# A change to a kernel

A Trainium2 kernel in raw Bass. Each change is traced through the code before it is run; then its result is given, and at the end why.

## The inputs

From the reference program:

~~~python
kernel_name = 'mk_flamingo_gated_d2_seqx_r8_b286d2'
~~~

The reference program's inputs, by name, type and shape:

~~~text
x: float32 [4, 256, 128]
ctx_512: float32 [4, 512, 64]
g_xattn: float32 [2]
g_ffn: float32 [2]
L0_xattn_Wk: float32 [128, 128]
L0_xattn_bk: float32 [128]
L0_xattn_Wq: float32 [128, 128]
L0_xattn_bq: float32 [128]
L0_xattn_Wv: float32 [128, 128]
L0_xattn_bv: float32 [128]
L0_xattn_Wck: float32 [64, 128]
L0_xattn_bck: float32 [128]
L0_xattn_Wcq: float32 [128, 128]
L0_xattn_bcq: float32 [128]
L0_xattn_Wcv: float32 [64, 128]
L0_xattn_bcv: float32 [128]
L0_xattn_Wp: float32 [128, 128]
L0_xattn_bp: float32 [128]
L0_ffn_gate_w: float32 [8, 128]
L0_ffn_wi_gate: float32 [8, 512, 128]
L0_ffn_wi_up: float32 [8, 512, 128]
L0_ffn_wo: float32 [8, 128, 512]
L1_xattn_Wq: float32 [128, 128]
L1_xattn_bq: float32 [128]
L1_xattn_Wk: float32 [64, 128]
L1_xattn_bk: float32 [128]
L1_xattn_Wv: float32 [64, 128]
L1_xattn_bv: float32 [128]
L1_ffn_Wg: float32 [8, 128]
L1_ffn_bg: float32 [8]
L1_ffn_w1: float32 [8, 256, 128]
L1_ffn_w2: float32 [8, 128, 128]
~~~

## The kernel

This version passes the check below. Parts that the changes do not touch are left out, as marked.

~~~python
from contextlib import ExitStack
import concourse.bass as bass
from concourse import mybir
F32 = mybir.dt.float32
BF16 = mybir.dt.bfloat16
U32 = mybir.dt.uint32
ALU = mybir.AluOpType
ACT = mybir.ActivationFunctionType
AX = mybir.AxisListType
P = 128
BANK = 512
EPS = 1e-5
# ... lines 13 to 17 left out
def flamingo_gated_kernel(nc, a, out):
    B, S, D = a["x"].shape
# ... lines 20 to 23 left out
    NT = B * S // P
    QT = S // P
    NC = B * SC // P
    CT = SC // P
    TOK = B * S
    E = a["L0_ffn_gate_w"].shape[0]
# ... lines 30 to 47 left out
    with ctx:
        def sb(name, shape, dt=F32):
            return ctx.enter_context(nc.sbuf_tensor(name, shape, dt))
        def sem(name):
            return ctx.enter_context(nc.semaphore(name))
        x_sb = sb("x_sb", [P, NT, D])
# ... lines 54 to 74 left out
        tanh_g = sb("tanh_g", [P, 4])
# ... lines 76 to 92 left out
        h_t = sb("h_t", [P, TOK])
# ... lines 94 to 101 left out
        N_P_PARTS = P_BATCHES * 3 * XW // (2 * BANK)
        N_P_MORE = NPT - 2 * (2 * XW // BANK) - N_P_PARTS
        p_more = sb("p_more", [P, N_P_MORE * BANK])
        p_slots = [x.rearrange("p (s n) -> p s n", n=BANK)[:, i, :]
                   for x, m in ((qk[:, :, :].rearrange("p s n -> p (s n)"), 2 * XW // BANK),
                                (qk_r[:, :, :].rearrange("p s n -> p (s n)"), 2 * XW // BANK),
                                (p_more[:, :], N_P_MORE),
                                (parts[:, 0:P_BATCHES].rearrange("p b c n -> p (b c n)")[:, 0:N_P_PARTS * 2 * BANK]
                                 .bitcast(F32), N_P_PARTS)) for i in range(m)]
        ot_sb = sb("ot_sb", [P, BANK])
# ... lines 112 to 118 left out
        y_sb, y_t = h_sb, h_t
        x1_sb = sb("x1_sb", [P, NT, D])
        c_sb = x1_sb[:, :, :].rearrange("p t (u d) -> p (t u) d", d=DC)
# ... lines 122 to 130 left out
        comb = sb("comb", [P, NT, E])
        def q_place(first, n):
            return qcat[:, :].rearrange("p a b n -> p (a b n)").bitcast(F32)[:, first:first + n]
        def k_place(slot, first, n):
            return kcat[:, slot].rearrange("p b n -> p (b n)").bitcast(F32)[:, first:first + n]
# ... lines 136 to 156 left out
        back_at = sb("back_at", [P, E, 3], U32)
        spare = parts[:, :, :, :].rearrange("p b c n -> p (b c n)").bitcast(F32)
        xs = spare[:, 0:E * 3 * (D + 1)].rearrange("p (e t d) -> p e t d", e=E, t=3)
        raw1_f = spare[:, E * 3 * (D + 1):E * 3 * (D + 1) + N_SPARE * EW]
        def raw_f(e):
            return k_place(e // 2, e % 2 * EW, EW) if e < E - N_SPARE else raw1_f[:, (e - E + N_SPARE) * EW:(e - E + N_SPARE + 1) * EW]
        def w_t_f(e):
            return k_place(3, e * EW, EW) if e < 2 else raw_f(e - 2)
        raw = [raw_f(e).rearrange("p (m n d) -> p m n d", m=3, n=NF0) for e in range(E)]
        w_t = [w_t_f(e).rearrange("p (m f) -> p m f", m=3) for e in range(E)]
        hh = q_place(0, 2 * NF0 * SLOTS).rearrange("p (s f k) -> p s f k", s=2, f=NF0)
        hh1 = q_place(0, 2 * BANK).rearrange("p (s k) -> p s k", s=2)
        xs_t = p_more[:, 0:2 * SLOTS].rearrange("p (s k) -> p s k", s=2)
        AFTER_HH = 2 * NF0 * SLOTS
        eo = q_place(AFTER_HH, 2 * 3 * D).rearrange("p (s t d) -> p s t d", s=2, t=3)
        got = sb("got", [P, 2, NT, D])
# ... lines 173 to 179 stand in the diff
        w1_t = k_place(0, 0, E * 3 * P).rearrange("p (e m f) -> p e m f", e=E, m=3)
        p1 = qk[:, :, 0:SC]
        p1_t = qk_r[:, :, 0:SC]
        s1_nmax = sb("s1_nmax", [P, NT])
        s1_sum = sb("s1_sum", [P, NT])
        s1_rec = sb("s1_rec", [P, NT])
        psum = ctx.enter_context(nc.psum_tensor("psum", [P, 8 * BANK], F32))
        def bank(i, n=1):
            return psum[:, i * BANK:(i + n) * BANK]
        in_x = [sem(f"in_x{i}") for i in range(2)]
        in_ctx = [sem(f"in_ctx{i}") for i in range(2)]
        in_wck = sem("in_wck")
        in_wq = sem("in_wq")
        in_w = sem("in_w")
        wide_in = sem("wide_in")
        in_late = sem("in_late")
# ... lines 196 to 214 left out
        split_in = sem("split_in")
        mrow_in = [sem(f"mrow_in{n}") for n in range(2 * B)]
        s2_full = sem("s2_full")
        p_in = sem("p_in")
        masked = sem("masked")
        pv_done = sem("pv_done")
        ot_in = sem("ot_in")
        o_full = sem("o_full")
        o_clear = sem("o_clear")
        y_tail = sem("y_tail")
        rec_in = sem("rec_in")
        y_in = sem("y_in")
        xb_in = sem("xb_in")
        yt_full = sem("yt_full")
        yt_in = sem("yt_in")
        gw_in = sem("gw_in")
# ... lines 231 to 237 stand in the diff
        lg_full = [sem(f"lg_full{i}") for i in range(2)]
        gap_in = [sem(f"gap_in{i}") for i in range(2)]
        e_gap_in = [sem(f"e_gap_in{i}") for i in range(2)]
        pick_in = sem("pick_in")
        zeroed = sem("zeroed")
        put_in = sem("put_in")
        back_in = sem("back_in")
        put_out = sem("put_out")
        xs_in = [sem(f"xs_in{e}") for e in range(E)]
        xt_full = sem("xt_full")
        xt_in = sem("xt_in")
        eo_out = [sem(f"eo_out{i}") for i in range(2)]
        got_in = [[sem(f"got_in{s}{k}") for k in range(2)] for s in range(2)]
        count_full = sem("count_full")
        raw_in = [sem(f"raw_in{e}") for e in range(E)]
        raw1_in = sem("raw1_in")
        tr_full = [sem(f"tr_full{i}") for i in range(2)]
        wt_in = [sem(f"wt_in{i}") for i in range(2)]
        gu_full = [sem(f"gu_full{i}") for i in range(2)]
        sg_in = [sem(f"sg_in{i}") for i in range(2)]
        hh_in = [sem(f"hh_in{i}") for i in range(2)]
        dn_full = [sem(f"dn_full{i}") for i in range(2)]
        dn_taken = [sem(f"dn_taken{i}") for i in range(2)]
# ... lines 261 to 270 left out
        stored = sem("stored")
# ... lines 272 to 276 left out
            def link(ins):
                count[0] += 1
                ins.then_inc(s, 1)
                eng.wait_ge(s, count[0])
# ... lines 281 to 316 left out
        turn_at = {u[1]: i for i, u in enumerate(pass1) if u[0] == "turn"}
        turn_at[NPART - 1] = len(pass1)
        split_after = {b: max(i for i, u in enumerate(pass1) if u[0] != "turn" and u[1] == b)
# ... lines 320 to 328 left out
        NHT = TOK // BANK
        TPH = BANK // P
# ... lines 331 to 340 left out
        TAKE_AT = 9
        N_ZERO = 2
        FAR = 1.0e6
        N_CONSTS = 13
        DOWN_AFTER = 1
        KV1_BANK = [2, 3, 4, 5] * 2
        N_IN_LATE = 10
        N_IN_WCK, N_IN_WQ, N_IN_W = 2, 6, 7
        UNITS1 = [(s, e) for s in range(NHT) for e in range(E)]
        CHOOSE_AFTER, WEIGH_AFTER = 2, 3
        HALF_AFTER = 1
        DN_BANK = [6, 7, 1, 0]
        W_BANK = [4, 5]
        HT_BANK, Q1_BANK = [0, 7], [4, 6]
        W1_BANK = [0, 1, 0, 1, 0, 5, 6, 5]
        LAST_DOWN = [6, 7, 1]
# ... lines 357 to 362 stand in the diff
        COUNT_BANK = [0, 7]
        GW_AT = 2 * P
        RSTD_AFTER, RSTD_PUT = 3 * H + 2 * QUAD - 1, 8
        def every(cat, b, r):
            return cat[r:P:GROUP, b]
        def lay_out_q(b):
            for r in range(NPROD):
                yield every(qcat, b, r), parts[:, b, Q_PART[r], 0:QW]
        def lay_out_k(b, first, end):
            for r in range(NPROD):
                yield every(kcat, b, r)[:, :, first:end], parts[:, b, K_PART[r], QW + first:QW + end]
        SPLIT_DVE = 2
        SPLIT_POOL = 1
        def wait_laid(eng, b):
            eng.wait_ge(cat_in[b], 16 * 2 * NPROD)
            if b == 0:
# ... lines 379 to 402 left out
        def _(sp):
            x_in, c_in = a["x"].rearrange("b (t p) d -> p (b t) d", p=P), a["ctx_512"].rearrange("b (t p) d -> p (b t) d", p=P)
            sp.dma_start(x_sb[:, 0:QT, :], x_in[:, 0:QT, :]).then_inc(in_x[0], 16)
            sp.dma_start(c_sb[:, 0:CT, :], c_in[:, 0:CT, :]).then_inc(in_ctx[0], 16)
            for w, name in ((w_q, "Wq"), (w_cq, "Wcq"), (w_k, "Wk")):
                sp.dma_start(w[:, :], a["L0_xattn_" + name]).then_inc(in_wq, 16)
            sp.dma_start(x_sb[:, QT:NT, :], x_in[:, QT:NT, :]).then_inc(in_x[1], 16)
            sp.dma_start(c_sb[:, CT:NC, :], c_in[:, CT:NC, :]).then_inc(in_ctx[1], 16)
            def pad(b):
                for r in (M_ROW, M_ROW + 1):
                    sp.dma_start(every(kcat, b, r), ones_b[:, :]).then_inc(pad_in[b], 16)
                    sp.dma_start(every(qcat, b, r), zeros[:, 0:QW // 2].bitcast(BF16)).then_inc(pad_in[b], 16)
            def lay_out_batch(b):
                sp.wait_ge(parts_in, b + 1)
                for q, k in zip(lay_out_q(b), lay_out_k(b, 0, KW)):
                    for dst, src in (q, k):
                        sp.dma_start(dst, src).then_inc(cat_in[b], 16)
            sp.wait_ge(zero_in, 2)
            pad(0)
            sp.wait_ge(early_in, 1)
            for dst, src in lay_out_k(0, S, KW):
                sp.dma_start(dst, src).then_inc(cat_in[0], 16)
            sp.wait_ge(early_in, 2)
            for dst, src in lay_out_q(0):
                sp.dma_start(dst, src).then_inc(cat_in[0], 16)
            sp.wait_ge(parts_in, 1)
            for dst, src in lay_out_k(0, 0, S):
                sp.dma_start(dst, src).then_inc(self_in, 16)
            count = [0]
            def load(dst, src):
                sp.dma_start(dst, src).then_inc(in_late, 16)
# ... lines 434 to 445 left out
            def load_experts(b):
                if b < 3:
                    sp.wait_ge(s2_full, 3 * H * (b + 1))
                for e in (2 * b, 2 * b + 1):
                    for m, w in enumerate(expert_weights(e)):
                        sp.dma_start(raw[e][:, m, :, :], w).then_inc(raw_in[e], 16)
# ... lines 452 to 455 left out
            for n in range(NPART):
                sp.wait_ge(s1_free, turn_at[n] + 1)
                for par in range(PAR):
# ... lines 459 to 461 left out
                    if n % 2 == 0 and par == 0:
                        sp.wait_ge(pad_in[n // 2], 16 * 4)
                    sp.dma_start(dst[:, PP * (n % 2):PP * (n % 2 + 1), :],
# ... lines 465 to 471 left out
                if n in (2, 3):
                    for rows, w in zero_rows[n - 2:n - 1]:
                        n_each = rows.shape[0] * rows.shape[1] // P // w
                        sp.dma_start(rows.rearrange("r d -> (r d)").rearrange("(p m w) -> p m w", p=P, w=w),
# ... lines 476 to 479 left out
            sp.wait_ge(pv_done, NG)
            load_experts(3)
            sp.wait_ge(put_out, 16 * 2 * NT)
            for e in range(E):
                first = e * SLOTS
                sp.dma_start(xs[:, e, 0:2, :], rows_in[first:first + 2 * P, :].rearrange("(p t) d -> p t d", t=2))\
                    .then_inc(xs_in[e], 16)
                sp.dma_start(xs[0:ST_ROWS[2], e, 2, :], rows_in[first + 2 * P:first + SLOTS, :]).then_inc(xs_in[e], 16)
            w1 = a["L1_ffn_w1"].rearrange("e (m p) d -> m p e d", m=2)
            raw1_of = [w1[0], w1[1], a["L1_ffn_w2"].rearrange("e d f -> d e f")]
            sp.wait_ge(tr_full[0], 3 * E)
            for m in range(3):
                sp.dma_start(raw1[:, :, m, :], raw1_of[m]).then_inc(raw1_in, 16)
            for i in range(2):
                sp.wait_ge(eo_out[i], 16 * 3 * (E // 2))
            back = rows_back.rearrange("(k t p) d -> k p t d", k=2, p=P)
            for s in range(NHT):
                half = slice(s * TPH, (s + 1) * TPH)
# ... lines 498 to 507 stand in the diff
            made = [0]
            def const(ins):
                made[0] += 1
                ins.then_inc(consts, 1)
                pool.wait_ge(consts, made[0])
            link(pool.memset(ident[:, :], 0.0))
            const(pool.affine_select(out=ident[:, :], in_=ident[:, :], pattern=[[-1, P]], compare_op=ALU.not_equal,
                                     fill=1.0, base=0, channel_multiplier=1))
            const(pool.memset(half_neg[:, :], -0.5))
            const(pool.memset(c_t[DC:DC + 1, 0:SC], 1.0))
            pool.memset(ones_b[:, :], 1.0).then_inc(zero_in, 1)
            def rstd_group(i, first, end):
                tiles = slice(first, end)
                pool.wait_ge(stats_in[i], end)
                link(pool.tensor_scalar(ln_rstd[:, tiles], ln_mv[:, tiles, 1], EPS, None, ALU.add))
                pool.tensor_tensor(ln_rstd[:, tiles], ln_rstd[:, tiles], half_neg[:, tiles],
# ... lines 524 to 548 left out
            link(pool.tensor_scalar(rank_off[:, :], rank_off[:, :], CAPACITY - 0.5, float(TOK), ALU.is_ge, ALU.mult))
            const(pool.tensor_scalar(rank_off[:, :], rank_off[:, :], -1.0, None, ALU.add))
# ... lines 551 to 562 left out
            def normalise(n):
                pool.wait_ge(rec_in, n + 1)
                link(pool.tensor_tensor(o_n[:, n % 2].rearrange("p k h d -> p (k h) d"),
                                        o_sb[:, n % 2].rearrange("p k h d -> p (k h) d")[:, :, 0:HD],
                                        o_rec[:, n % 2].rearrange("p k h -> p (k h)").unsqueeze(2)
                                        .to_broadcast([P, 2 * QT * QUAD, HD]), ALU.mult))
                b, at = n // (H // QUAD), n % (H // QUAD) * QUAD * HD
                pool.tensor_tensor(y_sb[:, QT * b:QT * (b + 1), at:at + QUAD * HD],
                                   o_n[:, n % 2, 0:QT].rearrange("p t h d -> p t (h d)"),
                                   o_n[:, n % 2, QT:2 * QT].rearrange("p t h d -> p t (h d)"),
                                   ALU.add).then_inc(y_in, 1)
            def add_bias():
                pool.wait_ge(in_late, 16 * N_IN_LATE)
                pool.wait_ge(tanh_in, 1)
                link(pool.tensor_tensor(b_p[:, :], b_p[:, :], bp_v[:, :], ALU.add))
                link(pool.tensor_scalar(bp_g[:, :], b_p[:, :], tanh_g[:, 0:1], None, ALU.mult))
                pool.tensor_tensor(x1_sb[:, :, :], x_sb[:, :, :], bp_g[:, :].unsqueeze(1).to_broadcast([P, NT, D]),
                                   ALU.add).then_inc(xb_in, 1)
            def split_max(n):
                pool.wait_ge(s1_free, split_after[n] + 1)
                whole = nmax[:, n % 2].rearrange("p t r q k -> p (t r) (q k)")
                part = [nmax_p[:, n % 2, :, i, :] for i in range(3)]
                link(pool.tensor_copy(part[0], whole))
                link(pool.tensor_tensor(nmax_r[:, :, :], whole, part[0], ALU.subtract))
# ... lines 587 to 621 left out
            for e in range(E):
                pool.wait_ge(dn_taken[0], e + 1)
                for t in range(NST):
                    if e == E - 1 and t > 0:
                        pool.wait_ge(dn_taken[0], E + t)
# ... lines 627 to 634 left out
        def _(act):
# ... lines 636 to 649 left out
            for j, (kind, i) in enumerate(jobs):
# ... lines 651 to 671 left out
                if kind == "ct":
                    act.activation(c_t[0:DC, i * BANK:(i + 1) * BANK], src[0:DC, :], ACT.Copy).then_inc(job_act, 1)
                elif kind == "xt":
                    act.activation(h_t[:, i * S:(i + 1) * S], src[:, 0:S], ACT.Copy).then_inc(job_act, 1)
# ... lines 676 to 700 left out
            act.activation(tanh_g[:, :], gates[:, :], ACT.Tanh).then_inc(tanh_in, 1)
# ... lines 702 to 708 left out
            for i in range(N_P_PARTS):
                for n in range(i * 2 * BANK // (3 * XW), ((i + 1) * 2 * BANK - 1) // (3 * XW) + 1):
# ... lines 711 to 718 left out
            for u in range(3 * NHEAD):
                head, w = 2 * (u // 6) + u % 2, (S + P if u % 6 < 2 else BANK)
# ... lines 721 to 732 left out
            def take_ht(i):
                act.wait_ge(ht_full[i], 1)
                act.activation(h_t[:, 0:BANK], bank(0), ACT.Copy).then_inc(ht_act[i], 1)
# ... lines 736 to 744 left out
            def routed_experts():
                def take_down(e):
                    act.wait_ge(dn_full[0], e + 1)
                    if e >= 2:
                        act.wait_ge(eo_out[e % 2], 48 * (e // 2))
                    act.activation(eo[:, e % 2, 0:2], bank(6)[:, 0:2 * D].rearrange("p (t d) -> p t d", t=2), ACT.Copy)
                    for side in range(2):
                        ins = act.activation(eo[0:HALF, e % 2, 2, side * HALF:(side + 1) * HALF],
                                             bank(6)[side * HALF:(side + 1) * HALF, 2 * D:2 * D + HALF], ACT.Copy)
                    ins.then_inc(dn_taken[0], 1)
                for e in range(E):
                    for f in range(NF0):
                        i = NF0 * e + f
                        act.wait_ge(gu_full[0], i + 1)
                        if i >= 2:
                            act.wait_ge(hh_in[0], i - 1)
                        act.activation(sg[:, i % 2, 0:SLOTS], bank(2 + 2 * (i % 2))[:, 0:SLOTS],
                                       ACT.Silu).then_inc(sg_in[0], 1)
                        if f == DOWN_AFTER and e > 0:
                            take_down(e - 1)
                act.wait_ge(eo_out[(E - 1) % 2], 48 * ((E - 1) // 2))
                for t in range(NST - 1):
                    act.wait_ge(dn_full[0], E + t)
                    act.activation(eo[:, (E - 1) % 2, t], down_bank(E - 1, t)[:, t * D:(t + 1) * D],
                                   ACT.Copy).then_inc(dn_taken[0], 1)
                act.wait_ge(dn_full[0], E + 2)
                for side in range(2):
                    ins = act.activation(eo[0:HALF, (E - 1) % 2, 2, side * HALF:(side + 1) * HALF],
                                         down_bank(E - 1, 2)[side * HALF:(side + 1) * HALF, 2 * D:2 * D + HALF], ACT.Copy)
                ins.then_inc(dn_taken[0], 1)
            def dense_experts():
# ... lines 776 to 785 stand in the diff
                if n == WEIGH_AT:
                    weigh(0)
                take_weights(n // 3, n % 3)
            routed_experts()
            for j in range(2 * B):
                act.wait_ge(kv1_full, j + 1)
                src = bank(KV1_BANK[j])
                if j < B:
                    act.activation(k1_t[:, j * BANK:(j + 1) * BANK], src, ACT.Copy).then_inc(kv1_act, 1)
                else:
                    dst = v1[:, CT * (j - B):CT * (j - B + 1), :]
                    act.activation(dst, src.rearrange("p (t d) -> p t d", t=CT), ACT.Copy).then_inc(kv1_act, 1)
            act.activation(table[:, :], half_neg[:, 0:1], ACT.Exp)
            def take_weights1(e):
                act.wait_ge(tr_full[1], e + 1)
                act.activation(w1_t[:, e], bank(W1_BANK[e])[:, 0:3 * P].rearrange("p (m f) -> p m f", m=3),
                               ACT.Copy).then_inc(wt_in[1], 1)
            for e in range(E - 3):
                take_weights1(e)
            def take_rows(s):
                act.wait_ge(ht_full[2], s + 1)
                act.activation(h_t[:, s * BANK:(s + 1) * BANK], bank(HT_BANK[s]), ACT.Copy).then_inc(ht_act[2], 1)
# ... lines 808 to 828 left out
        def _(dve):
# ... lines 830 to 834 left out
            def halves(s):
                return range(s * TPH, (s + 1) * TPH)
            def statistics(i, s, x):
                tiles = range(*groups_of(i)[s])
                for t in tiles:
                    ins = dve.bn_stats(ln_stats[:, t, :], x[:, t, :])
                link(ins)
                for t in tiles:
                    dve.bn_aggr(ln_mv[:, t, :], ln_stats[:, t, :]).then_inc(stats_in[i], 1)
            def normalise(i, s, x):
                dve.wait_ge(rstd_in[i], s + 1)
                for t in range(*groups_of(i)[s]):
                    dve.tensor_scalar(h_sb[:, t, :], x[:, t, :], ln_mv[:, t, 0:1], ln_rstd[:, t:t + 1],
                                      ALU.subtract, ALU.mult).then_inc(h_in[i], 1)
            dve.memset(zeros[:, :], 0.0).then_inc(zero_in, 1)
            dve.wait_ge(in_x[0], 16)
            statistics(0, 0, x_sb)
            dve.wait_ge(in_wck, 16 * N_IN_WCK)
            permute(w_perm[0:DC + 1, 3, :], w_ck)
            normalise(0, 0, x_sb)
# ... lines 855 to 858 left out
            statistics(0, 1, x_sb)
            def split(b, first, end, last):
                cols = slice(first, end)
                link(dve.tensor_copy(parts[:, b, 0, cols], qk[:, b, cols]))
                ins = dve.tensor_tensor(qk_r[:, b, cols], qk[:, b, cols], parts[:, b, 0, cols], ALU.subtract)
                if last:
# ... lines 865 to 868 left out
                link(dve.tensor_copy(parts[:, b, 1, cols], qk_r[:, b, cols]))
                ins = dve.tensor_tensor(parts[:, b, 2, cols], qk_r[:, b, cols], parts[:, b, 1, cols], ALU.subtract)
                ins.then_inc(parts_in if last else early_in, 1)
            dve.wait_ge(job_act, taken_count(job_at("ck", 0)))
            split(0, QW + S, XW, False)
            statistics(0, 2, x_sb)
            normalise(0, 1, x_sb)
            dve.wait_ge(job_act, taken_count(job_at("q", 0)))
            split(0, 0, QW, False)
            normalise(0, 2, x_sb)
# ... lines 879 to 884 left out
            def split_max(n):
                dve.wait_ge(s1_free, split_after[n] + 1)
                whole = nmax[:, n % 2].rearrange("p t r q k -> p (t r) (q k)")
                part = [nmax_p[:, n % 2, :, i, :] for i in range(3)]
                link(dve.tensor_copy(part[0], whole))
                link(dve.tensor_tensor(nmax_r[:, :, :], whole, part[0], ALU.subtract))
# ... lines 891 to 905 left out
            for i, u in enumerate(pass1):
# ... lines 907 to 929 left out
            def divide_last(n):
# ... lines 931 to 934 left out
                link(dve.tensor_tensor(o_n[:, n % 2], turned[:, :, :, 0:HD],
                                       o_rec[:, n % 2].unsqueeze(3).to_broadcast([P, 2 * QT, QUAD, HD]), ALU.mult))
                b, at = n // (H // QUAD), n % (H // QUAD) * QUAD * HD
                dve.tensor_tensor(y_sb[:, QT * b:QT * (b + 1), at:at + QUAD * HD],
                                  o_n[:, n % 2, 0:QT].rearrange("p t h d -> p t (h d)"),
                                  o_n[:, n % 2, QT:2 * QT].rearrange("p t h d -> p t (h d)"),
                                  ALU.add).then_inc(y_tail, 1)
# ... lines 942 to 945 left out
            def add_projected(number, place, at, first, end):
                rows = x1_sb[:, first:end, :].rearrange("p t d -> p (t d)")
                dve.wait_ge(proj_full, number)
                dve.scalar_tensor_tensor(out=rows, in0=bank(place)[:, at:at + (end - first) * P], scalar=tanh_g[:, 0:1], in1=rows,
                                         op0=ALU.mult, op1=ALU.add).then_inc(x1_in, 1)
            def take_ht(i):
                dve.wait_ge(ht_full[i], 2)
                dve.tensor_copy(h_t[:, BANK:TOK], bank(1)).then_inc(ht_dve[i], 1)
            def choose(layer, group=0, first=0, end=NT):
                tiles, n = slice(first, end), end - first
                dve.wait_ge(lg_full[layer], group + 1)
                src = bank(LG_BANK[layer][group])[:, first * E:end * E].rearrange("p (t e) -> p t e", t=n)
                if layer == 0:
                    link(dve.tensor_copy(lg[:, tiles, :], src))
                else:
                    link(dve.tensor_tensor(lg[:, tiles, :], src, b_g[:, :].unsqueeze(1).to_broadcast([P, n, E]), ALU.add))
# ... lines 962 to 964 left out
                dve.tensor_tensor(gap[:, tiles], top[:, tiles, 1], top[:, tiles, 0], ALU.subtract).then_inc(gap_in[layer], 1)
                for t in range(first, end):
                    ins = dve.max_index(top_i[:, t, :], top[:, t, :], lg[:, t, :])
                link(ins)
                link(dve.tensor_copy(top_f[:, :, tiles], top_i[:, tiles, 0:2].rearrange("p t k -> p k t")))
                link(dve.tensor_tensor(pick[:, :, tiles, :],
                                       iota_e[:, :].unsqueeze(1).unsqueeze(1).to_broadcast([P, 2, n, E]),
                                       top_f[:, :, tiles].unsqueeze(3).to_broadcast([P, 2, n, E]), ALU.is_equal))
                if layer == 0:
                    dve.tensor_copy(pick_b[:, :, tiles, :], pick[:, :, tiles, :]).then_inc(pick_in, 1)
            def weigh(layer):
                dve.wait_ge(e_gap_in[layer], 1)
                link(dve.tensor_scalar(w_top[:, 1, :], e_gap[:, :], 1.0, None, ALU.add))
                link(dve.reciprocal(w_top[:, 0, :], w_top[:, 1, :]))
                link(dve.tensor_tensor(w_top[:, 1, :], w_top[:, 0, :], e_gap[:, :], ALU.mult))
            def combine():
                link(dve.tensor_tensor(pick[:, :, :, :].rearrange("p k t e -> p (k t) e"),
                                       pick[:, :, :, :].rearrange("p k t e -> p (k t) e"),
# ... lines 983 to 988 stand in the diff
                n = end - first
                def of(x):
                    return x[:, :, first:end]
                link(dve.scalar_tensor_tensor(out=of(slot_base), in0=of(top_f), scalar=float(SLOTS),
                                              in1=of(slot_base), op0=ALU.mult, op1=ALU.add))
                dve.wait_ge(count_full, group + 1)
                link(dve.tensor_tensor(chosen[:, :, first:end, :],
                                       bank(COUNT_BANK[group])[:, 0:2 * n * E].rearrange("p (k t e) -> p k t e", k=2, t=n),
                                       pick[:, :, first:end, :], ALU.mult))
                link(dve.tensor_reduce(of(cnt), chosen[:, :, first:end, :], AX.X, ALU.add))
                dve.tensor_scalar(of(valid), of(cnt), float(CAPACITY) + 0.5, None, ALU.is_le)
                link(dve.tensor_tensor(of(slot), of(slot_base), of(cnt), ALU.add))
                link(dve.scalar_tensor_tensor(out=of(put_f), in0=of(valid), scalar=-FAR, in1=of(slot),
                                              op0=ALU.mult, op1=ALU.add))
                link(dve.tensor_scalar(of(put_f), of(put_f), FAR, None, ALU.add))
                dve.tensor_copy(of(put_at), of(put_f)).then_inc(put_in, 1)
            def weigh_routed():
                weigh(0)
                link(dve.tensor_tensor(flat(w_top), flat(w_top), flat(valid), ALU.mult))
                link(dve.tensor_scalar(flat(w_top), flat(w_top), tanh_g[:, 2:3], None, ALU.mult))
            def ways_back():
                for e in range(E):
                    dve.wait_ge(xs_in[e], 16 * 2)
                for rows, tiles in ((slice(0, P), slice(0, 2)), (slice(0, ST_ROWS[2]), slice(2, NST))):
                    number = xs[rows, :, tiles, D]
                    f, n = back_f[rows, :, tiles], tiles.stop - tiles.start
                    link(dve.tensor_scalar(f, number, 0.0, FAR, ALU.is_equal, ALU.mult))
                    link(dve.tensor_tensor(f, f, number, ALU.add))
                    link(dve.tensor_tensor(f, f, rank_off[rows, tiles].unsqueeze(1)
                                           .to_broadcast([rows.stop, E, n]), ALU.add))
                    dve.tensor_copy(back_at[rows, :, tiles], f).then_inc(back_in, 1)
            def routed_experts():
# ... lines 1021 to 1024 left out
                for e in range(E):
                    for f in range(NF0):
                        i = NF0 * e + f
                        dve.wait_ge(sg_in[0], i + 1)
                        if f == 0 and e >= 2:
                            dve.wait_ge(dn_full[0], e - 1)
                        dve.tensor_tensor(hh[:, e % 2, f, 0:SLOTS], bank(3 + 2 * (i % 2))[:, 0:SLOTS],
                                          sg[:, i % 2, 0:SLOTS], ALU.mult).then_inc(hh_in[0], 1)
                        if f == 2 and e + 1 < E:
                            take_rows(e + 1)
                    if e == 0:
                        ways_back()
                for s in range(NHT):
                    dve.wait_ge(got_in[s][0], 16)
                    for t in halves(s):
                        ins = dve.scalar_tensor_tensor(out=x_sb[:, t, :], in0=got[:, 0, t, :],
                                                       scalar=w_top[:, 0, t:t + 1], in1=x1_sb[:, t, :],
                                                       op0=ALU.mult, op1=ALU.add)
                    link(ins)
                    dve.wait_ge(got_in[s][1], 16)
                    for t in halves(s):
                        ins = dve.scalar_tensor_tensor(out=x_sb[:, t, :], in0=got[:, 1, t, :],
                                                       scalar=w_top[:, 1, t:t + 1], in1=x_sb[:, t, :],
                                                       op0=ALU.mult, op1=ALU.add)
                    link(ins)
                    if s == 1:
# ... lines 1051 to 1084 stand in the diff
                        take_ht(3)
                    if i == CHOOSE_AFTER:
                        choose(1)
                    if i == WEIGH_AFTER:
                        weigh(1)
# ... lines 1090 to 1096 stand in the diff
            dve.wait_ge(s1_full, len(pass1) + 1)
            take_turned(NPART - 1, bank(0))
            divide_last(TAIL)
            take_rows_turned(y_t, yt_full, yt_in, ((1, 0, 0, 0, 4), (2, 1, 0, 4, EARLY)))
            dve.tensor_copy(gw_t[:, :, :], bank(1)[:, GW_AT:GW_AT + 2 * E].rearrange("p (l e) -> p l e", l=2))
            dve.tensor_copy(b1_col[:, :], bank(1)[:, GW_AT + 2 * E:GW_AT + 2 * E + 1]).then_inc(gw_in, 1)
            dve.wait_ge(xb_in, 1)
            take_values(TAIL + 1)
            add_projected(1, 0, 0, 0, 4)
            add_projected(2, 1, 2 * P, 4, EARLY)
            dve.wait_ge(x1_in, 2)
            statistics(1, 0, x1_sb)
            divide_last(TAIL + 1)
            normalise(1, 0, x1_sb)
            take_values(TAIL + 2)
            take_rows_turned(h_t, ht_full[1], ht_dve[1], ((1, 0, 0, 0, 4), (2, 1, 0, 4, EARLY)))
# ... lines 1113 to 1122 left out
            statistics(1, 1, x1_sb)
            normalise(1, 1, x1_sb)
            take_rows_turned(h_t, ht_full[1], ht_dve[1], ((3, 0, 0, EARLY, NT),))
# ... lines 1126 to 1132 left out
            def add_values(t):
                dve.wait_ge(o1_full, t + 1)
                dve.scalar_tensor_tensor(out=x1_sb[:, t, :], in0=bank(4 + t % 2)[:, 0:D], scalar=s1_rec[:, t:t + 1],
                                         in1=x_sb[:, t, :], op0=ALU.mult, op1=ALU.add).then_inc(x3_in, 1)
                if t % TPH == TPH - 1:
                    dve.wait_ge(x3_in, t + 1)
                    statistics(3, t // TPH, x1_sb)
            max1(0)
            normalise(2, 1, x_sb)
            for t in range(NT):
# ... lines 1143 to 1149 left out
                link(dve.tensor_tensor(s1_rec[:, t:t + 1], s1_rec[:, t:t + 1], tanh_g[:, 1:2], ALU.mult))
                if t >= 1:
                    add_values(t - 1)
                if t == NT - 2:
                    normalise(3, 0, x1_sb)
# ... lines 1155 to 1157 left out
        def _(pe):
            pe.wait_ge(consts, 1)
            def project(j):
                kind, i = jobs[j]
                before = [n for n in range(j) if job_bank[n] == job_bank[j]]
                if before:
                    wait_taken(pe, before[-1])
# ... lines 1165 to 1176 left out
                elif kind == "q":
                    wait_taken(pe, job_at("xt", i))
                    for c in range(2):
                        ins = pe.matmul(dst[:, c * S:(c + 1) * S], w_perm[:, c, :],
                                        h_t[:, i * S:(i + 1) * S], start=True, stop=True)
                elif kind == "k":
                    ins = pe.matmul(dst[:, 0:S], w_perm[:, 2, :],
                                    h_t[:, i * S:(i + 1) * S], start=True, stop=True)
# ... lines 1185 to 1191 left out
                elif kind == "v":
                    if i == 0:
                        pe.wait_ge(in_w, 16 * N_IN_W)
                    for t in range(QT):
                        tok = (QT * i + t) * P
                        ins = pe.matmul(dst[:, t * P:(t + 1) * P], h_t[:, tok:tok + P], w_v[:, :],
# ... lines 1198 to 1216 left out
            def pass1_unit(i):
# ... lines 1218 to 1232 left out
                if kind != "cross":
                    w = BANK // heads
                    for turn in range(2):
                        for n in range(heads):
                            for par in range(PAR):
                                rows = slice(64 * par, 64 * par + 64)
                                shift = slice(64 * (1 + par - turn), 64 * (1 + par - turn) + P)
# ... lines 1240 to 1242 left out
                for n in range(heads):
                    for par in range(PAR):
                        half = slice(64 * par, 64 * par + 64)
                        q, k = qcat[half, b, heads * g + n], kcat[half, b, heads * g + n]
# ... lines 1247 to 1256 left out
            def scores2(step):
# ... lines 1258 to 1264 left out
                for c in range(2):
                    for par in range(PAR):
                        half = slice(64 * par, 64 * par + 64)
                        dst, q, k = s2_bank(s2_place[2 * step + par]), qcat[half, b, g], kcat[half, b, g]
# ... lines 1269 to 1278 left out
            def values(n, r, heads=range(QUAD)):
# ... lines 1280 to 1291 left out
                for j in heads:
# ... lines 1293 to 1295 left out
                    if r < 2:
                        p = p[:, (0 if r == 0 else S):(S if r == 0 else S + P)]
                        cols, v = slice(r * P, S), QT * b + r
                    else:
                        c = r - 2
                        p = p[:, (c % 2) * S:(c % 2 + 1) * S]
                        cols, v = slice(S, 2 * S), NT + CT * b + c
                    ins = pe.matmul(bank(o_bank(n))[32 * j:32 * j + HA, cols], v_aug[:, v, h, :], p,
# ... lines 1304 to 1351 left out
            def route_rows(taken, place, first, end):
                pe.wait_ge(ht_dve[1], taken)
                for t in range(first, end):
                    ins = pe.matmul(bank(place)[:, t * E:(t + 1) * E], h_t[:, t * P:(t + 1) * P], gw_t[:, 0, :],
# ... lines 1356 to 1428 left out
            def transpose_half(i, s):
                for t in range(TPH):
                    pe.wait_ge(h_in[i], s * TPH + t + 1)
                    ins = pe.transpose(bank(s)[:, t * P:(t + 1) * P], h_sb[:, s * TPH + t, :], ident[:, :])
                ins.then_inc(ht_full[i], 1)
            def router():
                for t in range(NT):
                    pe.wait_ge((ht_act if t < TPH else ht_dve)[3], 1)
                    ins = pe.matmul(bank(LG_BANK[1][0])[:, t * E:(t + 1) * E], h_t[:, t * P:(t + 1) * P], gw_t[:, 1, :],
                                    start=True, stop=True)
                ins.then_inc(lg_full[1], 1)
            def routed_experts():
# ... lines 1441 to 1448 left out
                def go_down(e):
                    pe.wait_ge(wt_in[0], 3 * (e + 1))
                    pe.wait_ge(hh_in[0], NF0 * (e + 1))
                    if e > 0:
                        pe.wait_ge(dn_taken[0], e)
                    last = e == E - 1
                    for t in range(NST - 1):
                        for f in range(NF0):
                            ins = pe.matmul(down_bank(e, t)[:, t * D:(t + 1) * D], hh[:, e % 2, f, t * P:(t + 1) * P],
                                            w_t[e][:, 2, f * P:(f + 1) * P], start=(f == 0), stop=(f == NF0 - 1))
                        if last:
                            ins.then_inc(dn_full[0], 1)
                    for f in range(NF0):
                        for side in range(2):
                            first = f * P + side * HALF
                            ins = pe.matmul(down_bank(e, 2)[side * HALF:(side + 1) * HALF, 2 * D:2 * D + HALF],
                                            hh[:, e % 2, f, 2 * P:SLOTS], w_t[e][:, 2, first:first + HALF],
                                            start=(f == 0), stop=(f == NF0 - 1), skip_group_check=True)
                    ins.then_inc(dn_full[0], 1)
                transpose_rows(0)
                for e in range(E):
                    for f in range(NF0):
# ... lines 1471 to 1476 left out
                        if i >= 2:
                            pe.wait_ge(hh_in[0], i - 1)
# ... lines 1479 to 1481 left out
                        ins.then_inc(gu_full[0], 1)
                        if f == DOWN_AFTER and e > 0:
                            go_down(e - 1)
                        if f == 2 and e + 1 < E:
                            transpose_rows(e + 1)
                go_down(E - 1)
            def dense_experts():
                transpose_half(3, 0)
                def go_down(n):
                    s, e = UNITS1[n]
                    pe.wait_ge(hh_in[1], n + 1)
                    if n >= 4:
                        pe.wait_ge(dn_taken[1], n - 3)
                    for t in range(TPH):
                        ins = pe.matmul(bank(DN_BANK[n % 4])[:, t * P:(t + 1) * P], hh1[:, n % 2, t * P:(t + 1) * P],
                                        w1_t[:, e, 2, :], start=True, stop=True)
                    ins.then_inc(dn_full[1], 1)
                for i, (s, e) in enumerate(UNITS1):
                    if e == 0:
                        pe.wait_ge([ht_act, ht_dve][s][3], 1)
                    if i == 1:
# ... lines 1503 to 1512 stand in the diff
                    elif i == HALF_AFTER + 1:
                        for n in range(i):
# ... lines 1515 to 1521 stand in the diff
            turn_weights(3)
            count_rows(1, EARLY, NT)
            turn_weights(3 * E - turned[0])
            routed_experts()
            def context(j):
                if j >= 4:
                    pe.wait_ge(kv1_act, j - 3)
                dst = bank(KV1_BANK[j])
                if j < B:
                    ins = pe.matmul(dst, w1_k[:, :], c_t[:, j * SC:(j + 1) * SC], start=True, stop=True)
                else:
                    for c in range(CT):
                        tok = (CT * (j - B) + c) * P
                        ins = pe.matmul(dst[:, c * P:(c + 1) * P], c_t[:, tok:tok + P], w1_v[:, :],
                                        start=True, stop=True)
                ins.then_inc(kv1_full, 1)
# ... lines 1538 to 1541 left out
            pe.wait_ge(dn_taken[0], E + 2)
# ... lines 1543 to 1552 left out
            def turn_half(s):
                for t in range(TPH):
                    pe.wait_ge(h_in[2], s * TPH + t + 1)
                    ins = pe.transpose(bank(HT_BANK[s])[:, t * P:(t + 1) * P], h_sb[:, s * TPH + t, :], ident[:, :])
                ins.then_inc(ht_full[2], 1)
            def queries1(s):
# ... lines 1559 to 1561 left out
                pe.matmul(bank(Q1_BANK[s]), w1_q[:, :], h_t[:, s * BANK:(s + 1) * BANK],
# ... lines 1563 to 1569 left out
            def scores1(t):
                pe.wait_ge(q1_act, t // TPH + 1)
# ... lines 1572 to 1574 left out
                pe.matmul(bank(t % 2), q1_t[:, t // TPH, t % TPH * P:(t % TPH + 1) * P], k1_t[:, b * SC:(b + 1) * SC],
# ... lines 1576 to 1625 left out
~~~

## The check

Each version is built for the chip and then run in the instruction-level simulator with its race detector on. The run must end, and the outputs must be finite and agree with the reference within bounds. A version can fail by a data race, a semaphore race, a deadlock, NaN or inf, wrong values, a read of memory that it has not written, or a refusal by the build. The simulator fills memory that was never written with NaN and refuses most reads of bytes that still belong to an earlier tile. The race detector takes semaphore waits and drains, with what follows from them, as order. Queue order serves between TensorE's matmuls and transposes, except in the row-tile case below; on another engine it does not order a compute instruction's write after an earlier compute instruction's read, whatever the distance. It also counts as data races, when nothing orders them, two engines on one PSUM bank and 32-partition quadrant, reads included; two matmuls from different row tiles of one tiling mode into one bank and quadrant; and two Pool instructions in which different Q7 cores both read or both write the same 16 partitions, the cores being counted from each operand's start partition. A wait on an engine's compute instruction covers its earlier compute instructions. Most reads of SBUF or PSUM bytes last written under another tensor's name are refused, padding included.

## Change 1, to the kernel above

~~~diff
--- before.py
+++ after.py
@@ -173,7 +173,6 @@
         bv_wide = got[:, 0, 0, :]
         k1_t = q_place(AFTER_HH + 6 * D, NC * P)
         sg = qk_r[:, :, SC:SC + BANK]
-        acc = k_place(3, 0, NT * D).rearrange("p (t d) -> p t d", t=NT)
         v1 = q_place(AFTER_HH + 6 * D + NC * P, NC * D).rearrange("p (t d) -> p t d", t=NC)
         q1_t = qk[:, :, SC:SC + BANK]
         raw1 = raw1_f.rearrange("p (e m d) -> p e m d", e=E, m=3)
@@ -231,7 +230,6 @@
         proj_full = sem("proj_full")
         x1_in = sem("x1_in")
         x3_in = sem("x3_in")
-        x4_in = sem("x4_in")
         ht_full = [sem(f"ht_full{i}") for i in range(4)]
         ht_act = [sem(f"ht_act{i}") for i in range(4)]
         ht_dve = [sem(f"ht_dve{i}") for i in range(4)]
@@ -357,6 +355,10 @@
         def down_bank(e, t):
             return bank(LAST_DOWN[t] if e == E - 1 else 6)
         WEIGH_AT = 12
+        def parts_of(i):
+            if i < len(UNITS1) - 1:
+                return [slice(0, BANK)]
+            return [slice(0, BANK // 2), slice(BANK // 2, BANK)]
         def taken_after(i):
             return 0 if i < WEIGH_AFTER else min(i, 2 * (i - WEIGH_AFTER) + 1)
         LG_BANK = [(1, 3), (0,)]
@@ -498,10 +500,10 @@
                 for k in range(2):
                     sp.dma_start(got[:, k, half, :], back[k, :, half, :]).then_inc(got_in[s][k], 16)
             out_v = out.rearrange("b (t p) d -> p (b t) d", p=P)
-            for s in range(NHT):
-                sp.wait_ge(x4_in, s + 1)
-                sp.dma_start(out_v[:, s * TPH:(s + 1) * TPH, :], x_sb[:, s * TPH:(s + 1) * TPH, :]).then_inc(stored, 16)
-            sp.wait_ge(stored, 16 * NHT)
+            for n, tiles in ((E, slice(0, TPH)), (2 * E, slice(TPH, TPH + 2)), (2 * E + 1, slice(TPH + 2, NT))):
+                sp.wait_ge(dn_taken[1], n)
+                sp.dma_start(out_v[:, tiles, :], x_sb[:, tiles, :]).then_inc(stored, 16)
+            sp.wait_ge(stored, 16 * 3)
         @block.gpsimd
         def _(pool):
             link = linker(pool, pool_step)
@@ -776,10 +778,12 @@
                 take_ht(3)
                 act.activation(table[:, :], half_neg[:, 0:1], ACT.Silu)
                 for i in range(len(UNITS1)):
-                    act.wait_ge(gu_full[1], i + 1)
                     if i >= 2:
                         act.wait_ge(hh_in[1], i - 1)
-                    act.activation(sg[:, i % 2, :], bank(2 + 2 * (i % 2)), ACT.Silu).then_inc(sg_in[1], 1)
+                    for c, cols in enumerate(parts_of(i)):
+                        act.wait_ge(gu_full[1], i + c + 1)
+                        act.activation(sg[:, i % 2, cols], bank(2 + 2 * ((i + c) % 2))[:, cols],
+                                       ACT.Silu).then_inc(sg_in[1], 1)
                     if i == WEIGH_AFTER:
                         weigh(1)
             for n in range(3 * E):
@@ -983,6 +987,8 @@
                                        w_top[:, :, :].rearrange("p k t -> p (k t)").unsqueeze(2)
                                        .to_broadcast([P, 2 * NT, E]), ALU.mult))
                 link(dve.tensor_tensor(comb[:, :, :], pick[:, 0, :, :], pick[:, 1, :, :], ALU.add))
+                flat_comb = comb[:, :, :].rearrange("p t e -> p (t e)")
+                link(dve.tensor_scalar(flat_comb, flat_comb, tanh_g[:, 3:4], None, ALU.mult))
             def flat(x):
                 return x[:, :, :].rearrange("p k t -> p (k t)")
             def route(group, first, end):
@@ -1051,34 +1057,27 @@
                         normalise(2, 0, x_sb)
                     statistics(2, s, x_sb)
             def dense_experts():
+                def take_tiles(n, first, end, src_bank):
+                    s, e = UNITS1[n]
+                    for t in range(first, end):
+                        src, dst = bank(src_bank)[:, t * P:(t + 1) * P], x_sb[:, s * TPH + t, :]
+                        before = x1_sb[:, s * TPH + t, :] if e == 0 else dst
+                        ins = dve.scalar_tensor_tensor(out=dst, in0=src, scalar=comb[:, s * TPH + t, e:e + 1],
+                                                       in1=before, op0=ALU.mult, op1=ALU.add)
+                    return ins
                 def take_down(n):
-                    s, e = UNITS1[n]
                     dve.wait_ge(dn_full[1], n + 1)
-                    if e > 0:
+                    if n % E > 0:
                         dve.wait_ge(dn_taken[1], n)
-                    for t in range(TPH):
-                        src, dst = bank(DN_BANK[n % 4])[:, t * P:(t + 1) * P], acc[:, s * TPH + t, :]
-                        weight = comb[:, s * TPH + t, e:e + 1]
-                        if e == 0:
-                            ins = dve.tensor_scalar(dst, src, weight, None, ALU.mult)
-                        else:
-                            ins = dve.scalar_tensor_tensor(out=dst, in0=src, scalar=weight, in1=dst,
-                                                           op0=ALU.mult, op1=ALU.add)
-                    ins.then_inc(dn_taken[1], 1)
-                    if e == E - 1:
-                        dve.wait_ge(dn_taken[1], n + 1)
-                        half = slice(s * TPH, (s + 1) * TPH)
-                        whole = "p t d -> p (t d)"
-                        dve.scalar_tensor_tensor(out=x_sb[:, half, :].rearrange(whole),
-                                                 in0=acc[:, half, :].rearrange(whole), scalar=tanh_g[:, 3:4],
-                                                 in1=x1_sb[:, half, :].rearrange(whole),
-                                                 op0=ALU.mult, op1=ALU.add).then_inc(x4_in, 1)
+                    take_tiles(n, 0, TPH, DN_BANK[n % 4]).then_inc(dn_taken[1], 1)
+                last = len(UNITS1) - 1
                 for i in range(len(UNITS1)):
-                    dve.wait_ge(sg_in[1], i + 1)
                     if i >= 2:
                         dve.wait_ge(dn_full[1], i - 1)
-                    dve.tensor_tensor(hh1[:, i % 2, :], bank(3 + 2 * (i % 2)), sg[:, i % 2, :],
-                                      ALU.mult).then_inc(hh_in[1], 1)
+                    for c, cols in enumerate(parts_of(i)):
+                        dve.wait_ge(sg_in[1], i + c + 1)
+                        dve.tensor_tensor(hh1[:, i % 2, cols], bank(3 + 2 * ((i + c) % 2))[:, cols],
+                                          sg[:, i % 2, cols], ALU.mult).then_inc(hh_in[1], 1)
                     if i == HALF_AFTER - 1:
                         normalise(3, 1, x1_sb)
                     if i == HALF_AFTER:
@@ -1090,7 +1089,10 @@
                         combine()
                     for n in range(taken_after(i - 1), taken_after(i)):
                         take_down(n)
-                take_down(len(UNITS1) - 1)
+                dve.wait_ge(dn_taken[1], last)
+                for c in range(2):
+                    dve.wait_ge(dn_full[1], last + c + 1)
+                    take_tiles(last, 2 * c, 2 * c + 2, DN_BANK[(last + c) % 4]).then_inc(dn_taken[1], 1)
             dve.wait_ge(s1_free, len(pass1))
             dve.memset(bank(O_BANKS[1]), 0.0).then_inc(o_clear, 1)
             take_values(TAIL)
@@ -1503,10 +1505,14 @@
                         pe.wait_ge(x3_in, NT)
                     if i >= 2:
                         pe.wait_ge(hh_in[1], i - 1)
-                    for m in range(2):
-                        ins = pe.matmul(bank(2 + 2 * (i % 2) + m), w1_t[:, e, m, :],
-                                        h_t[:, s * BANK:(s + 1) * BANK], start=True, stop=True)
-                    ins.then_inc(gu_full[1], 1)
+                    for c, cols in enumerate(parts_of(i)):
+                        if c == 1:
+                            pe.wait_ge(hh_in[1], i)
+                        of_half = h_t[:, s * BANK:(s + 1) * BANK][:, cols]
+                        for m in range(2):
+                            ins = pe.matmul(bank(2 + 2 * ((i + c) % 2) + m)[:, cols], w1_t[:, e, m, :], of_half,
+                                            start=True, stop=True)
+                        ins.then_inc(gu_full[1], 1)
                     if i == HALF_AFTER:
                         transpose_half(3, 1)
                         router()
@@ -1515,7 +1521,14 @@
                             go_down(n)
                     elif i > HALF_AFTER + 1:
                         go_down(i - 1)
-                go_down(len(UNITS1) - 1)
+                last = len(UNITS1) - 1
+                for c in range(2):
+                    pe.wait_ge(dn_taken[1], last + c - 3)
+                    pe.wait_ge(hh_in[1], last + c + 1)
+                    for t in range(2 * c, 2 * c + 2):
+                        ins = pe.matmul(bank(DN_BANK[(last + c) % 4])[:, t * P:(t + 1) * P], hh1[:, last % 2, t * P:(t + 1) * P],
+                                        w1_t[:, UNITS1[last][1], 2, :], start=True, stop=True)
+                    ins.then_inc(dn_full[1], 1)
             turn_rows(h_sb, h_ready, ht_full[1], 0, EARLY, NT)
             turn_weights(1)
             route_rows(3, LG_BANK[0][1], EARLY, NT)
~~~

### Trace

1. Hunks in order.
 - `acc` (k_place(3, …)) and semaphore `x4_in` are dropped.
 - `parts_of(i)` is new: one slice of 512 columns, or two of 256 for the last unit.
 - SP stores the output in three parts, on `dn_taken[1]`, `stored` to 48.
 - ACT: the `hh_in[1]` wait moves ahead, and Silu runs per part from bank 2 or 4.
 - `combine` multiplies `comb` by `tanh_g[:, 3:4]`.
 - DVE: `take_tiles` accumulates into `x_sb`, starting from `x1_sb`; hh1 is made per part; the last down result is taken in two parts.
 - PE: gate/up runs per part in banks 2 to 5; the last down projection goes to two banks, with two increments of `dn_full[1]`.

2. Sizes. `W1_BANK` has 8 entries, one per expert, so E = 8. `KV1_BANK` has 2·B = 8 entries, so B = 4. `HT_BANK` has two entries, so NHT = 2; with TPH = 4, NT = 8. UNITS1 has 16 units and `last` = 15.

3. PE gate/up. Units 0 to 14 have one slice, so unit 0 writes banks 2 and 3 and sets `gu_full[1]` to 1; unit 7 writes banks 4 and 5 and sets 8. Unit 15, c=0, writes banks 4 and 5, columns 0:256, after `hh_in[1]` >= 14. That value covers unit 13, the previous user of these banks. For c=1, (15+1)%2 = 0, so banks 2 and 3, columns 256:512, are written. Could unit 14 still be reading them? `pe.wait_ge(hh_in[1], i)` waits for 15, whose DVE read followed `sg_in[1]` >= 15, hence the ACT read too. Both readers are finished. The counts reach 16 and 17.

4. ACT. At i=15, `hh_in[1]` >= 14 frees sg slot 1 from unit 13. Part 0 waits `gu_full[1]` >= 16 and reads bank 4; part 1 waits 17 and reads bank 2, columns 256:512. These are the banks and columns PE wrote. `sg_in[1]` becomes 16 and 17. At i=2 the moved wait is `hh_in[1]` >= 1, made by DVE unit 0 without anything from ACT unit 2, so its new position makes no cycle.

5. DVE hh1. At i=15 `dn_full[1]` >= 14 means go_down(13), the last reader of hh1 slot 1, is complete. Part 0 waits `sg_in[1]` >= 16 and reads bank 5; part 1 waits 17 and reads bank 3, columns 256:512. Meanwhile PE works in its down banks 6, 7, 1 and 0. No bank is shared with the reads. `hh_in[1]` ends at 17.

6. Down projection. DN_BANK = [6, 7, 1, 0]. go_down(14) uses bank 1 after `dn_taken[1]` >= 11, covering unit 10. The last unit, c=0, uses DN_BANK[3] = 0 after `dn_taken[1]` >= 12, covering unit 11, and `hh_in[1]` >= 16, so hh1 columns 0:256 exist. For c=1, DN_BANK[16 % 4] = 6, last used by unit 12; the wait is 13, and `hh_in[1]` >= 17. Would DVE reading bank 0 meet PE writing bank 6? The banks differ, so there is no collision. Tiles t=2,3 sit at columns 256:512 on both sides.

7. Deadlock question. taken_after(3) = 1, taken_after(4) = 3, taken_after(14) = 14, taken_after(15) = 15. At i=3 DVE takes n=0; PE ran go_down(0) at i=2. At i=15 DVE makes both hh1 parts, then take_down(14) needs `dn_full[1]` 15. PE reaches go_down(14) after unit 15's second part, which needs only `hh_in[1]` 15 from DVE unit 14. DVE unit 14 needs `sg_in[1]` 15 and `dn_full[1]` 13, both from earlier work. The final PE waits, 12 and 13 on `dn_taken[1]`, are satisfied by take_down(11) and take_down(12), before DVE blocks on `dn_full[1]` 16. No cycle forms.

8. Accumulator. Unit 0 reads `x1_sb` tiles 0..3 and writes `x_sb` tiles 0..3; unit 1 waits `dn_taken[1]` >= 1 before reading them; unit 7 waits 7. Unit 8 has n % E = 0 and no wait, but it writes tiles 4..7, untouched by units 0..7. Units 9 to 14 wait n, and unit 15 waits 15 before its halves. Tiles 4,5 and then 6,7 are disjoint.

9. Is the earlier write of `x_sb` a write after an unfinished read? Its printed late readers are `normalise(2, …)`, `statistics(2, …)` and `add_values`, all DVE. `add_values(7)` is followed by `dve.wait_ge(x3_in, t + 1)` = 8 ahead of `statistics(3, 1, …)`. That wait covers the earlier DVE reads as well, and also completes the `x1_sb` writes that unit 0 and unit 8 read. Pool's `add_bias` read is behind `xb_in`, which DVE waits for. Other users in omitted lines cannot be checked.

10. `comb`. The sum is linked, the in-place scaling is linked, and the first take comes at i=3 after `combine()`. The `tanh_g` column 3 belongs to the single Tanh activation over [P, 4], which earlier DVE instructions on columns 0 to 2 already use. Algebraically x1 + Σ(tanh·w·d) equals the old x1 + tanh·Σ(w·d); only fp32 rounding differs. `combine` is printed only for layer 1; layer 0 uses `weigh_routed`, so no weight is scaled twice.

11. Legality. The new scalar_tensor_tensor has one PSUM input, one SBUF input and a [P, 1] SBUF scalar, all fp32 at partition 0. The Trainium skill's PSUM page permits at most one PSUM tensor input to a VectorE instruction. Tiles of 128 columns stay within a bank, as do the 256-column matmuls.

12. Output. The SP wait for 8 means units 0..7 are complete, giving tiles 0..3. Wait 16 gives tiles 4,5 and wait 17 tiles 6,7; the slices cover 0:4, 4:6 and 6:8. Later writes of `x_sb` are in other tiles. `dn_taken[1]` is incremented by DVE alone; although units 7 and 8 have no wait between them, the PSUM page gives VectorE a strict FIFO queue and the check lets a wait on a later instruction cover earlier ones. Three stores bring `stored` to 48, the awaited value. The completion wait asks for every increment, so no partial value is used.

13. Forecast. No fault was found. The riskiest access is unit 15's second gate/up part in banks 2 and 3, closed by `pe.wait_ge(hh_in[1], i)`. Next is the early overwrite of `x_sb`, closed by the `x3_in` wait in `add_values`. Residual risk lies in omitted lines, such as another user of a removed name. A pass is expected.

Verdict before the run: it passes the check (chance of passing: 90 in 100).

### Result

The version passed the check.

## Why change 1 passed

A near version failed with a data race:

~~~text
PsumBankConflict: PSUM bank conflict (core 0): Activation READ(psum) and the earlier PE WRITE(psum) both use PSUM bank 4, partitions 0-31, and nothing orders them: the earlier instruction is PE instruction #2018 and engine Activation is only synchronized with PE instructions through #2017.
Prior Instruction I-5223 :  PE Matmult out=[dt.float32@psum_set+2304:[[4096, 128], [1, 256]]] in=[dt.float32@h_t_set+768:[[1024, 128], [1, 256]], dt.float32@kcat_set+2688:[[12288, 128], [1, 128]]] start_tensor_calc=True stop_tensor_calc=True tile_size=(128, 128) tile_position=(0, 0) 
[cut]
~~~

From that version to this one (the hunks that bear on the fault; 4 others are left out):

~~~diff
--- before.py
+++ after.py
@@ -783,5 +783,6 @@
                     for c, cols in enumerate(parts_of(i)):
                         act.wait_ge(gu_full[1], i + c + 1)
-                        act.activation(sg[:, i % 2, cols], bank(2 + 2 * (i % 2))[:, cols], ACT.Silu).then_inc(sg_in[1], 1)
+                        act.activation(sg[:, i % 2, cols], bank(2 + 2 * ((i + c) % 2))[:, cols],
+                                       ACT.Silu).then_inc(sg_in[1], 1)
                     if i == WEIGH_AFTER:
                         weigh(1)
@@ -1076,6 +1077,6 @@
                     for c, cols in enumerate(parts_of(i)):
                         dve.wait_ge(sg_in[1], i + c + 1)
-                        dve.tensor_tensor(hh1[:, i % 2, cols], bank(3 + 2 * (i % 2))[:, cols], sg[:, i % 2, cols],
-                                          ALU.mult).then_inc(hh_in[1], 1)
+                        dve.tensor_tensor(hh1[:, i % 2, cols], bank(3 + 2 * ((i + c) % 2))[:, cols],
+                                          sg[:, i % 2, cols], ALU.mult).then_inc(hh_in[1], 1)
                     if i == HALF_AFTER - 1:
                         normalise(3, 1, x1_sb)
@@ -1505,8 +1506,10 @@
                     if i >= 2:
                         pe.wait_ge(hh_in[1], i - 1)
-                    for cols in parts_of(i):
+                    for c, cols in enumerate(parts_of(i)):
+                        if c == 1:
+                            pe.wait_ge(hh_in[1], i)
                         of_half = h_t[:, s * BANK:(s + 1) * BANK][:, cols]
                         for m in range(2):
-                            ins = pe.matmul(bank(2 + 2 * (i % 2) + m)[:, cols], w1_t[:, e, m, :], of_half,
+                            ins = pe.matmul(bank(2 + 2 * ((i + c) % 2) + m)[:, cols], w1_t[:, e, m, :], of_half,
                                             start=True, stop=True)
                         ins.then_inc(gu_full[1], 1)
~~~

The weak place is unit 15, now split in two. PE may write part 1 while ACT and DVE still read part 0. The passing version moves part 1 to other banks with `bank(2 + 2 * ((i + c) % 2) + m)[:, cols]`: part 0 sits in banks 4 and 5, part 1 in banks 2 and 3, and both readers use the same `(i + c) % 2`. Banks 2 and 3 last held unit 14, so `pe.wait_ge(hh_in[1], i)` waits for 15; unit 14's DVE product is then done, and through `sg_in[1]` its ACT read.

The near version used `i % 2` for both parts. In its message the PE write at offset 2304 is 4·512 + 256, bank 4 columns 256:512; `kcat_set+2688` is 7·384, expert 7; `h_t_set+768` is 512 + 256. That is unit 15's second gate matmul, #2018. ACT had waited only for part 0, through #2017, so the ACT read is likely part 0's Silu on columns 0:256. Disjoint columns do not help: the message counts bank and partitions, and the PSUM page likewise says a different address in one bank and quadrant still collides.

On a chip. No chip run of this version is shown, and a pass in the simulator leaves that open.

The trace in hindsight. Steps 3 and 4 decided it: part 1 in banks 2 and 3, with unit 14's readers finished. They never ask directly about part 0's reads against part 1's writes, though their bank numbers answer it.

Step 5 is false in "Meanwhile PE works in its down banks 6, 7, 1 and 0". During part 0's read of bank 5, PE may be writing banks 2 and 3, and bank 7 is finished, since `dn_full[1]` >= 14 covers go_down(13); the later down banks are 1, 0 and 6. The banks still differ.

Step 9 rests on left-out lines: the printed loop calls `add_values(t - 1)` only up to tile 6, so the call for tile 7 is unprinted. The pass settles that doubt for the simulator only, and the one over removed names altogether.

To carry over. When one PSUM result is split so that a reader starts on the first part while PE writes the second, check that the parts use different banks or different 32-partition quadrants (disjoint columns are not enough) and that the previous readers of the second part's bank and quadrant are waited for.
